# A change to a kernel

A Trainium2 kernel in raw Bass. Each change is traced through the code before it is run; then its result is given, and at the end why.

## The inputs

From the reference program:

~~~python
kernel_name = 'mk_pixart_resid_d1_seqx_r4_2f8f26'
~~~

The reference program's inputs, by name, type and shape:

~~~text
x: float32 [2, 1024, 256]
ctx_1024: float32 [2, 154, 256]
condB_tau: float32 [2]
fside_BxS2_0: float32 [2, 154]
L0_xcond_Wq: float32 [256, 256]
L0_xcond_bq: float32 [256]
L0_xcond_Wk: float32 [256, 256]
L0_xcond_bk: float32 [256]
L0_xcond_Wv: float32 [256, 256]
L0_xcond_bv: float32 [256]
L0_xcond_Wo: float32 [256, 256]
L0_xcond_bo: float32 [256]
L0_ffn_router_w: float32 [256, 8]
L0_ffn_router_b: float32 [8]
L0_ffn_w1: float32 [8, 256, 2048]
L0_ffn_b1: float32 [8, 2048]
L0_ffn_w2: float32 [8, 1024, 256]
L0_ffn_b2: float32 [8, 256]
~~~

## The kernel

This version passes the check below. Parts that the changes do not touch are left out, as marked.

~~~python
from contextlib import ExitStack
import numpy as np
import concourse.bass as bass
from concourse import mybir
ALU = mybir.AluOpType
ACT = mybir.ActivationFunctionType
AX_X = mybir.AxisListType.X
F32 = mybir.dt.float32
BF16 = mybir.dt.bfloat16
I32 = mybir.dt.int32
U32 = mybir.dt.uint32
P = 128
BATCH, SEQ, DIM = 2, 1024, 256
HEADS, HDIM = 16, 16
CTX = 154
CTX_PAD = 160
HEAD_ROWS = 128
REST = CTX - HEAD_ROWS
EXPERTS, HIDDEN = 8, 1024
EPS = 1e-5
SCALE = HDIM ** -0.5
TOKENS = BATCH * SEQ
TILES = TOKENS // P
CHUNK = 512
CHUNKS = TOKENS // CHUNK
TPC = CHUNK // P
KD = DIM // P
GROUPS = HEADS // 4
SLOT_TILES = TOKENS // P + EXPERTS - 1
# ... lines 30 to 35 stand in the diff
SPLIT = len(Q_PARTS) * HDIM
STACK = SPLIT + 3
HEADS_PER_BANK = BANK // CTX
SCORE_BANKS = -(-HEADS // HEADS_PER_BANK)
UNITS_PER_GROUP = 5
UNITS = GROUPS * UNITS_PER_GROUP
# ... lines 42 to 48 stand in the diff
        "ident": np.eye(P),
        "upper": (p[:, None] < p[None, :]) * 1.0,
# ... lines 51 to 62 left out
    at, spans = 0, {}
# ... lines 64 to 68 left out
def build(nc, x, ctx_t, tau, delta, wq, bq, wk, bk, wv, bv, wo, bo, rw, rb, weights, b1, b2, const, ones, out,
          q_parts, k_parts, d_parts, rows):
    ctx = ExitStack()
    early = ExitStack()
    with ctx:
        def sb(name, shape, dt=F32, stack=ctx):
            return stack.enter_context(nc.sbuf_tensor(name, shape, dt))
        def bank(name):
            return ctx.enter_context(nc.psum_tensor(name, [P, BANK], F32))
        def sem(name):
            return ctx.enter_context(nc.semaphore(name))
        consts = sb("consts", [P, CONSTANTS.shape[1]])
        slot_row = sb("slot_row", [P, SLOT_TILES], U32)
        tile_expert = sb("tile_expert", [1, SLOT_TILES], I32)
        def const_of(name):
# ... lines 84 to 111 stand in the diff
        bq_sb = sb("bq_sb", [P, KD], stack=early)
# ... lines 113 to 125 stand in the diff
        rstd1 = sb("rstd1", [P, TILES], stack=early)
        stats2 = sb("stats2", [P, TILES, 6], stack=early)
        mv2 = sb("mv2", [P, TILES, 2], stack=early)
# ... lines 129 to 143 stand in the diff
        onehot_b = sb("onehot_b", [P, TILES, EXPERTS], BF16, early)
        counts = sb("counts", [P, EXPERTS, TILES], stack=early)
# ... lines 146 to 159 left out
        ended = sb("ended", [P, SLOT_TILES, EXPERTS], stack=early)
# ... lines 161 to 184 stand in the diff
        d_stored = sem("d_stored")
        ones_loaded = sem("ones_loaded")
# ... lines 187 to 193 stand in the diff
        pool_ready = sem("pool_ready")
# ... lines 195 to 213 left out
        on_turned = sem("on_turned")
# ... lines 215 to 219 left out
        max_done = sem("max_done")
# ... lines 221 to 223 left out
        st_ready = sem("st_ready")
        probs_ready = sem("probs_ready")
        pv_done = sem("pv_done")
        proj_ready = sem("proj_ready")
# ... lines 228 to 230 left out
        x2t_ready = sem("x2t_ready")
        x2t_copied = sem("x2t_copied")
        logits_ready = sem("logits_ready")
        logits_done = sem("logits_done")
# ... lines 235 to 239 left out
        xin_ready = sem("xin_ready")
        xin_copied = sem("xin_copied")
        y_started = sem("y_started")
        h_ready = sem("h_ready")
# ... lines 244 to 254 stand in the diff
            sp.dma_start(x_sb[:, 0:TPC, :], x[0:CHUNK, :].rearrange("(t p) d -> p t d", p=P)).then_inc(s_x[0], 16)
            sp.dma_start(consts[:, :], const).then_inc(s_consts, 16)
            for dst, src in ((ctx_sb[:, :, :, :].rearrange("p k b s -> p (k b) s"), ctx_t),
# ... lines 258 to 266 left out
            for c in range(1, CHUNKS):
                sp.dma_start(x_sb[:, TPC * c:TPC * (c + 1), :],
                             x[CHUNK * c:CHUNK * (c + 1), :].rearrange("(t p) d -> p t d", p=P)).then_inc(s_x[c], 16)
            sp.dma_start(wo_sb[:, :, :], wo.rearrange("(k p) n -> p k n", p=P)).then_inc(s_out_weights, 16)
# ... lines 271 to 276 stand in the diff
            sp.dma_start(rows[TOKENS:TOKENS + P, :], row_buf[:, 0, :]).then_inc(zeros_stored, 16)
            sp.wait_ge(d_split_done, 1)
            sp.dma_start(d_parts.rearrange("b w s -> b (w s)"),
                         delta_split[:, :, :].rearrange("b w s -> b (w s)")).then_inc(d_stored, 16)
# ... lines 281 to 285 left out
            for b in range(BATCH):
                src = d_parts[b].rearrange("w (o s) -> w o s", o=1).to_broadcast([3, HEADS, CTX])
                sp.dma_start(k_stack[SPLIT:STACK, b, :, 0:CTX], src).then_inc(k_loaded, 16)
            sp.wait_ge(k_stored, 16)
            for b in range(BATCH):
                for n, part in enumerate(K_PARTS):
                    src = k_parts[:, part, CTX_PAD * b:CTX_PAD * b + CTX].rearrange("(h d) s -> d h s", d=HDIM)
                    sp.dma_start(k_stack[HDIM * n:HDIM * (n + 1), b, :, 0:CTX], src).then_inc(k_loaded, 16)
            def regroup_q(c):
# ... lines 295 to 297 left out
                sp.wait_ge(q_stored, 16 * (c + 1))
                if c >= 3:
# ... lines 300 to 340 stand in the diff
            pool.memset(row_buf[:, 0, :], 0.0).then_inc(pool_ready, 1)
            pool.memset(minus_half[:, :], -0.5).then_inc(pool_ready, 1)
            pool.memset(k_stack[:, :, :, CTX:CTX_PAD], 0.0).then_inc(pool_ready, 1)
# ... lines 344 to 358 left out
            def add_bo(c):
# ... lines 360 to 362 left out
                at = x_sb[:, TPC * c:TPC * (c + 1), :]
                pool.tensor_tensor(at, at, bo_sb[:, :].rearrange("p (o n) -> p o n", o=1).to_broadcast([P, TPC, DIM]),
                                   ALU.add).then_inc(x_biased, 1)
            def power2(t):
                pool.wait_ge(ln2_stats, t + 1)
# ... lines 368 to 374 stand in the diff
                    if c + 3 < CHUNKS and i == 8:
# ... lines 376 to 385 stand in the diff
                    pool.wait_ge(y_started, j - GATHERS + 1)
                pool.indirect_dma_start(slot_in[:, j % GATHERS, :], None, rows,
# ... lines 388 to 394 stand in the diff
                pool.tensor_tensor(y_acc[:, j, :], slot_in[:, j % GATHERS, DIM:2 * DIM],
                                   b2_sb[:, bass.ds(expert, 1), :].rearrange("p o n -> p (o n)"),
                                   ALU.add).then_inc(y_started, 1)
# ... lines 398 to 407 left out
        def _(pe):
# ... lines 409 to 444 left out
            def scores(c, i):
# ... lines 446 to 451 left out
                if i == 0:
                    pe.wait_ge(q_loaded[c], 16 * len(Q_PARTS))
                if n >= 2:
                    pe.wait_ge(max_done, n - 1)
# ... lines 456 to 462 stand in the diff
                pe.wait_ge(max_parts, c + 1)
                if c >= 2:
                    pe.wait_ge(x2t_copied, TPC * (c - 1))
# ... lines 466 to 471 left out
            def scores_t(c, u):
# ... lines 473 to 478 left out
                if n >= 2:
                    pe.wait_ge(probs_ready, n - 1)
                g, j = u // UNITS_PER_GROUP, u % UNITS_PER_GROUP - 1
                if j < 0:
# ... lines 483 to 495 stand in the diff
                n = UNITS * c + u
                group = GROUPS * c + u // UNITS_PER_GROUP
# ... lines 498 to 508 left out
                ins.then_inc(pv_done, 1)
# ... lines 510 to 553 stand in the diff
                    if i == 0 and c + 2 < CHUNKS:
# ... lines 555 to 564 left out
                    if c >= 1:
# ... lines 566 to 571 stand in the diff
            pe.matmul(score_ps[1][:, 0:TILES * EXPERTS], ones_b[:, :], hot, start=True, stop=True).then_inc(count_ready, 1)
# ... lines 573 to 577 left out
            experts = [None] * SLOT_TILES
            def load_expert(j):
                experts[j] = pe.value_load(tile_expert[0:1, j:j + 1], min_val=0, max_val=EXPERTS - 1)
            def turn_in(j):
# ... lines 582 to 584 left out
                for k in range(KD):
                    ins = pe.transpose(xin_ps[j % 2][:, P * k:P * (k + 1)], slot_in[:, j % GATHERS, P * k:P * (k + 1)], ident)
                ins.then_inc(xin_ready, 1)
# ... lines 588 to 610 stand in the diff
                                    w_sb[:, bass.ds(buffer + experts[j], 1), at:at + DIM].rearrange("p o n -> p (o n)"),
                                    start=(k == 0), stop=(k == KH - 1))
                ins.then_inc(y_ready, 1)
            pe.wait_ge(routed, 2)
            load_expert(0)
# ... lines 616 to 644 stand in the diff
        def _(act):
# ... lines 646 to 651 left out
            def q_highs(c):
                if c == 0:
                    act.wait_ge(s_q_weights, 32)
                for m in range(KD):
# ... lines 656 to 658 left out
                    act.activation(q_split[:, m, 0, :], work_ps[m][:, :], ACT.Identity,
                                   bias=bq_sb[:, m:m + 1]).then_inc(q_high, 1)
# ... lines 661 to 674 left out
            def copy_o(c, g):
                group = GROUPS * c + g
                act.wait_ge(pv_done, UNITS_PER_GROUP * (group + 1))
                if c >= 2:
                    act.wait_ge(o_turned, TPC * (c - 1))
# ... lines 680 to 698 stand in the diff
                    if i == 0 and c + 2 < CHUNKS:
# ... lines 700 to 706 left out
                    if c >= 1:
# ... lines 708 to 713 stand in the diff
                               ACT.Copy).then_inc(xin_copied, 1)
# ... lines 715 to 745 stand in the diff
            def step(ins):
                ins.then_inc(dve_step, 1)
                count[0] += 1
# ... lines 749 to 827 left out
            def maxes(c, i):
                n = STEPS * c + i
                t, first = i // SCORE_BANKS, HEADS_PER_BANK * (i % SCORE_BANKS)
# ... lines 831 to 835 left out
            def split_max(c):
# ... lines 837 to 839 left out
                split3(row_max[:, c % 2, :, :], max_rest[:, :, :], max_split[:, :, 0, :], max_split[:, :, 1, :],
# ... lines 841 to 878 stand in the diff
                    if c + 1 < CHUNKS:
# ... lines 880 to 882 left out
                    if c >= 1:
                        for at, do in ((OUT_AT, normalise), (OUT_AT + 2, residual), (OUT_AT + 3, norm2),
                                       (OUT_AT + 4, logits_of)):
                            if i >= at and (i - at) % 5 == 0 and (i - at) // 5 < TPC:
                                do(TPC * (c - 1) + (i - at) // 5)
                    if i == 8 and c + 3 < CHUNKS:
# ... lines 889 to 894 stand in the diff
                return ap.rearrange("p (o e) -> p o e", o=1).to_broadcast([P, TILES, EXPERTS])
            dve.wait_ge(logits_done, TILES)
# ... lines 897 to 971 left out
            step(dve.tensor_scalar(row_f[:, 1, :], row_f[:, 1, :], const_of("spare_row"), None, ALU.mult))
# ... lines 973 to 997 stand in the diff
                bias(j, j, 0, j)
# ... lines 999 to 1001 left out
                if j >= 2:
# ... lines 1003 to 1013 stand in the diff
                    else:
# ... lines 1015 to 1018 left out
def kernel(**inputs):
# ... lines 1020 to 1026 left out
    arrays = {
# ... lines 1028 to 1032 left out
        "wk": a["L0_xcond_Wk"].T, "bk": a["L0_xcond_bk"].reshape(KD, P).T,
        "wv": a["L0_xcond_Wv"].T, "bv": a["L0_xcond_bv"],
# ... lines 1035 to 1041 stand in the diff
    }
    nc = _bacc.Bacc("TRN2", target_bir_lowering=False, num_devices=1)
# ... lines 1044 to 1052 left out
    args.append(nc.dram_tensor("rows", (TOKENS + P, 2 * DIM), F32).ap())
# ... lines 1054 to 1056 left out
~~~

## The check

Each version is built for the chip and then run in the instruction-level simulator with its race detector on. The run must end, and the outputs must be finite and agree with the reference within bounds. A version can fail by a data race, a semaphore race, a deadlock, NaN or inf, wrong values, a read of memory that it has not written, or a refusal by the build. The simulator fills memory that was never written with NaN and refuses most reads of bytes that still belong to an earlier tile.

## Change 1, to the kernel above

~~~diff
--- before.py
+++ after.py
@@ -30,6 +30,7 @@
 QUARTERS = 4
 HQ = HIDDEN // QUARTERS
 KH = HQ // P
+HIDDEN_BLOCKS = 2 * KH
 BANK = 512
 Q_PARTS = (0, 0, 1, 1, 0, 2)
 K_PARTS = (0, 1, 0, 1, 2, 0)
@@ -42,7 +43,7 @@
 EXPERT_W = KD * 2 * HQ + KH * DIM
 EARLY_EXPERTS = 2
 OUT_AT = 3
-GATHERS = 3
+GATHERS = 4
 def constants():
     p = np.arange(P)
     parts = {
@@ -84,28 +85,34 @@
             return consts[:, SPANS[name][0]:SPANS[name][1]]
         ident = const_of("ident")
         ident_b = sb("ident_b", [P, P], BF16)[:, :]
+        b1_sb = sb("b1_sb", [P, QUARTERS * EXPERTS, HIDDEN_BLOCKS])
         sb("first_experts", [P, EARLY_EXPERTS * EXPERT_W], stack=early)
-        x_sb = sb("x_sb", [P, TILES, DIM], stack=early)
         q_stack = sb("q_stack", [P, 3, HEADS, CHUNK], BF16, early)
         xn = sb("xn", [P, 2, TPC, DIM], stack=early)
         xn_t = sb("xn_t", [P, KD, CHUNK], stack=early)
         q_split = sb("q_split", [P, KD, 3, CHUNK], BF16, early)
         q_rest = sb("q_rest", [P, KD, CHUNK], stack=early)
         k_stack = sb("k_stack", [P, BATCH, HEADS, CTX_PAD], BF16, early)
-        v_main = sb("v_main", [P, BATCH, HEADS, 32], stack=early)
-        v_rest = sb("v_rest", [P, BATCH, GROUPS, 4, 32], stack=early)
-        v_tmp = sb("v_tmp", [P, BATCH, DIM], stack=early)
         minus_max_sel = sb("minus_max_sel", [P, HEADS, HEAD_ROWS], BF16, early)
         minus_max_rest = sb("minus_max_rest", [P, HEADS, 32], BF16, early)
-        probs = sb("probs", [P, 4, CHUNK], stack=early)
-        attn_t = sb("attn_t", [P, 2, GROUPS, CHUNK], stack=early)
-        inverse = sb("inverse", [P, 2, HEADS], stack=early)
-        attn = sb("attn", [P, 2, DIM], stack=early)
-        attn_nt = sb("attn_nt", [P, 2, KD, P], stack=early)
-        bo_sb = sb("bo_sb", [P, DIM], stack=early)
         wq_sb = sb("wq_sb", [P, KD, DIM], stack=early)
         wk_sb = sb("wk_sb", [P, KD, DIM], stack=early)
         wv_sb = sb("wv_sb", [P, KD, DIM], stack=early)
+        row_max = sb("row_max", [P, 2, TPC, HEADS], stack=early)
+        max_rest = sb("max_rest", [P, TPC, HEADS], stack=early)
+        max_split = sb("max_split", [P, TPC, 3, HEADS], BF16, early)
+        max_t = sb("max_t", [P, 2, CHUNK], BF16, early)
+        v_main = sb("v_main", [P, BATCH, HEADS, 32], stack=early)
+        v_rest = sb("v_rest", [P, BATCH, GROUPS, 4, 32], stack=early)
+        probs = sb("probs", [P, 4, CHUNK], stack=early)
+        x_sb = sb("x_sb", [P, TILES, DIM], stack=early)
+        attn_t = sb("attn_t", [P, 2, GROUPS, CHUNK], stack=early)
+        inverse = sb("inverse", [P, TPC, HEADS], stack=early)
+        attn = sb("attn", [P, TPC, DIM], stack=early)
+        attn_nt = sb("attn_nt", [P, TPC, KD, P], stack=early)
+        row_buf = sb("row_buf", [P, TPC, 2 * DIM], stack=early)
+        x2n_t = sb("x2n_t", [P, TPC, KD, P], stack=early)
+        bo_sb = sb("bo_sb", [P, DIM], stack=early)
         wo_sb = sb("wo_sb", [P, KD, DIM], stack=early)
         rw_sb = sb("rw_sb", [P, KD, EXPERTS], stack=early)
         rb_sb = sb("rb_sb", [P, EXPERTS], stack=early)
@@ -113,13 +120,6 @@
         bk_sb = sb("bk_sb", [P, KD], stack=early)
         bv_sb = sb("bv_sb", [P, DIM], stack=early)
         tau_sb = sb("tau_sb", [P, BATCH], stack=early)
-        ctx_sb = sb("ctx_sb", [P, KD, BATCH, CTX_PAD], stack=early)
-        k_full = sb("k_full", [P, KD, BATCH, CTX_PAD], stack=early)
-        k_rest = sb("k_rest", [P, KD, BATCH * CTX_PAD], stack=early)
-        k_split = sb("k_split", [P, KD, 3, BATCH * CTX_PAD], BF16, early)
-        delta_sb = sb("delta_sb", [BATCH, CTX], stack=early)
-        delta_rest = sb("delta_rest", [BATCH, CTX], stack=early)
-        delta_split = sb("delta_split", [BATCH, 3, CTX], BF16, early)
         stats1 = sb("stats1", [P, TILES, 6], stack=early)
         mv1 = sb("mv1", [P, TILES, 2], stack=early)
         var1 = sb("var1", [P, TILES], stack=early)
@@ -129,15 +129,19 @@
         var2 = sb("var2", [P, TILES], stack=early)
         rstd2 = sb("rstd2", [P, TILES], stack=early)
         minus_half = sb("minus_half", [P, TPC], stack=early)
-        row_max = sb("row_max", [P, 2, TPC, HEADS], stack=early)
-        max_rest = sb("max_rest", [P, TPC, HEADS], stack=early)
-        max_split = sb("max_split", [P, TPC, 3, HEADS], BF16, early)
-        max_t = sb("max_t", [P, 2, CHUNK], BF16, early)
-        row_buf = sb("row_buf", [P, 2, 2 * DIM], stack=early)
-        x2n_t = sb("x2n_t", [P, 2, KD, P], stack=early)
         logits = sb("logits", [P, TILES, EXPERTS], stack=early)
         upper_b = sb("upper_b", [P, P], BF16, early)
         ones_b = sb("ones_b", [P, P], BF16, early)
+        setup = early.enter_context(ExitStack())
+        v_tmp = sb("v_tmp", [P, BATCH, DIM], stack=setup)
+        ctx_sb = sb("ctx_sb", [P, KD, BATCH, CTX_PAD], stack=setup)
+        k_full = sb("k_full", [P, KD, BATCH, CTX_PAD], stack=setup)
+        k_rest = sb("k_rest", [P, KD, BATCH * CTX_PAD], stack=setup)
+        k_split = sb("k_split", [P, KD, 3, BATCH * CTX_PAD], BF16, setup)
+        delta_sb = sb("delta_sb", [BATCH, CTX], stack=setup)
+        delta_rest = sb("delta_rest", [BATCH, CTX], stack=setup)
+        delta_split = sb("delta_split", [BATCH, 3, CTX], BF16, setup)
+        setup.close()
         best = sb("best", [P, TILES], stack=early)
         key = sb("key", [P, TILES, EXPERTS], stack=early)
         onehot = sb("onehot", [P, TILES, EXPERTS], stack=early)
@@ -161,24 +165,24 @@
         expert_f = sb("expert_f", [P, SLOT_TILES], stack=early)
         early.close()
         w_sb = sb("w_sb", [P, 2 * EXPERTS, EXPERT_W])
-        b1_sb = sb("b1_sb", [P, 2 * EXPERTS, 2 * HQ])
         b2_sb = sb("b2_sb", [P, EXPERTS, DIM])
+        slot_in = sb("slot_in", [P, GATHERS, 2 * DIM])
+        w1_now = sb("w1_now", [P, 2, KD, 2 * HQ])
+        hidden = sb("hidden", [P, 2, HIDDEN_BLOCKS, P])
+        gate = sb("gate", [P, 2, KH, P])
+        act_ut = sb("act_ut", [P, 2, KH, P])
         y_acc = sb("y_acc", [P, SLOT_TILES, DIM])
         slot_xt = sb("slot_xt", [P, SLOT_TILES, KD, P])
-        slot_in = sb("slot_in", [P, GATHERS, 2 * DIM])
-        hidden = sb("hidden", [P, 2, 2 * HQ])
-        gate = sb("gate", [P, 2, HQ])
-        act_u = sb("act_u", [P, 2, HQ])
-        act_ut = sb("act_ut", [P, 2, KH, P])
         banks = [bank(f"bank{n}") for n in range(8)]
         score_ps, st_ps, o_ps, work_ps = banks[0:2], banks[2:4], banks[4:6], banks[6:8]
-        h_ps, ut_ps, y_ps, xin_ps = banks[0:2], banks[2:4], banks[4:6], banks[6:8]
+        h_ps, y_ps, xin_ps = banks[0:2], banks[4:6], banks[6:8]
         s_consts = sem("s_consts")
         s_x = [sem(f"s_x{c}") for c in range(CHUNKS)]
         s_q_weights = sem("s_q_weights")
         s_kv_inputs = sem("s_kv_inputs")
         s_out_weights = sem("s_out_weights")
         s_delta = sem("s_delta")
+        s_biases = sem("s_biases")
         s_quarter = [sem(f"s_quarter{q}") for q in range(QUARTERS)]
         quarter_ready = sem("quarter_ready")
         k_stored = sem("k_stored")
@@ -187,7 +191,7 @@
         k_loaded = sem("k_loaded")
         q_stored = sem("q_stored")
         q_loaded = [sem(f"q_loaded{c}") for c in range(CHUNKS)]
-        rows_stored = [sem("rows_stored0"), sem("rows_stored1")]
+        rows_stored = [sem(f"rows_stored{n}") for n in range(TPC)]
         zeros_stored = sem("zeros_stored")
         gathered = [sem(f"gathered{n}") for n in range(GATHERS)]
         s_out = sem("s_out")
@@ -244,11 +248,15 @@
         biased = sem("biased")
         gate_ready = sem("gate_ready")
         u_ready = sem("u_ready")
-        ut_ready = sem("ut_ready")
-        ut_copied = sem("ut_copied")
+        w1_moved = sem("w1_moved")
         y_ready = sem("y_ready")
         y_added = sem("y_added")
         block = ctx.enter_context(nc.Block())
+        def stack_slot(c):
+            return (c + 2) % 3
+        def out_ps(t):
+            n = t % TPC if t >= TILES - TPC else 0
+            return (work_ps, score_ps, st_ps, o_ps)[n]
         STEPS = SCORE_BANKS * TPC
         @block.sync
         def _(sp):
@@ -271,6 +279,7 @@
             sp.dma_start(bo_sb[:, :], bo.rearrange("(o n) -> o n", o=1).to_broadcast([P, DIM])).then_inc(s_out_weights, 16)
             sp.dma_start(rw_sb[:, :, :], rw.rearrange("(k p) n -> p k n", p=P)).then_inc(s_out_weights, 16)
             sp.dma_start(rb_sb[:, :], rb.rearrange("(o n) -> o n", o=1).to_broadcast([P, EXPERTS])).then_inc(s_out_weights, 16)
+            sp.dma_start(b1_sb[:, :, :], b1.rearrange("p (e m) -> p e m", m=HIDDEN_BLOCKS)).then_inc(s_biases, 16)
             for n in range(3):
                 sp.dma_start(q_stack[SPLIT:STACK, n, :, :].rearrange("p h s -> p (h s)"), ones).then_inc(ones_loaded, 16)
             sp.wait_ge(pool_ready, 1)
@@ -300,41 +309,41 @@
                     sp.wait_ge(st_ready, UNITS * (c - 2))
                 for n, part in enumerate(Q_PARTS):
                     src = q_parts[c][:, part, :].rearrange("(h d) s -> d h s", d=HDIM)
-                    sp.dma_start(q_stack[HDIM * n:HDIM * (n + 1), c % 3, :, :], src).then_inc(q_loaded[c], 16)
+                    sp.dma_start(q_stack[HDIM * n:HDIM * (n + 1), stack_slot(c), :, :], src).then_inc(q_loaded[c], 16)
             def store_rows(t):
                 sp.wait_ge(ln2_done, t + 1)
-                sp.dma_start(rows[P * t:P * (t + 1), :], row_buf[:, t % 2, :]).then_inc(rows_stored[t % 2], 16)
+                sp.dma_start(rows[P * t:P * (t + 1), :], row_buf[:, t % TPC, :]).then_inc(rows_stored[t % TPC], 16)
             def load_experts(q, first, last):
                 for e in range(first, last):
                     sp.dma_start(w_sb[:, (q % 2) * EXPERTS + e, :], weights[q, :, e, :]).then_inc(s_quarter[q], 16)
             regroup_q(0)
-            for c in range(-1, CHUNKS + 1):
+            for c in range(-1, CHUNKS):
                 if c + 2 < CHUNKS:
                     regroup_q(c + 2)
                 if c == -1:
                     load_experts(0, 0, EARLY_EXPERTS)
+                if c == CHUNKS - 1:
+                    sp.wait_ge(st_ready, UNITS * c)
+                    load_experts(0, EARLY_EXPERTS, EXPERTS - 1)
                 if c >= 1:
                     for t in range(TPC):
                         store_rows(TPC * (c - 1) + t)
-            sp.wait_ge(logits_done, TILES)
-            for n in range(2):
-                sp.wait_ge(rows_stored[n], 16 * TILES // 2)
-            load_experts(0, EARLY_EXPERTS, EXPERTS)
-            def load_b1(q):
-                src = b1[q].rearrange("(o n) -> o n", o=1).to_broadcast([P, EXPERTS * 2 * HQ])
-                at = (q % 2) * EXPERTS
-                sp.dma_start(b1_sb[:, at:at + EXPERTS, :].rearrange("p e n -> p (e n)"), src).then_inc(s_quarter[q], 16)
-            load_b1(0)
+            sp.wait_ge(st_ready, UNITS * CHUNKS)
+            load_experts(0, EXPERTS - 1, EXPERTS)
+            for t in range(TILES - TPC, TILES):
+                store_rows(t)
+            sp.wait_ge(pv_done, UNITS * CHUNKS)
             sp.dma_start(b2_sb[:, :, :].rearrange("p e n -> p (e n)"),
-                         b2.rearrange("(o n) -> o n", o=1).to_broadcast([P, EXPERTS * DIM])).then_inc(s_quarter[0], 16)
-            load_b1(1)
-            load_experts(1, 0, EXPERTS)
+                         b2.rearrange("(o n) -> o n", o=1).to_broadcast([P, EXPERTS * DIM])).then_inc(s_biases, 16)
             for q in range(QUARTERS):
+                if q == 1:
+                    for e in range(EXPERTS):
+                        sp.wait_ge(xin_ready, 2 * e + 2)
+                        load_experts(q, e, e + 1)
                 if q >= 2:
                     sp.wait_ge(y_ready, SLOT_TILES * (q - 1))
-                    load_b1(q)
                     load_experts(q, 0, EXPERTS)
-                sp.wait_ge(s_quarter[q], 16 * (EXPERTS + 1 + (q == 0)))
+                sp.wait_ge(s_quarter[q], 16 * EXPERTS)
                 sp.sem_inc(quarter_ready, 1)
         @block.gpsimd
         def _(pool):
@@ -368,7 +377,7 @@
                 power(var2, rstd2, mv2, t, 1, rstd2_done)
             power1(0)
             power1(1)
-            for c in range(-1, CHUNKS + 1):
+            for c in range(-1, CHUNKS):
                 for i in range(STEPS):
                     if c >= 1 and i >= OUT_AT + 2 and (i - OUT_AT - 2) % 5 == 0 and (i - OUT_AT - 2) // 5 < TPC:
                         power2(TPC * (c - 1) + (i - OUT_AT - 2) // 5)
@@ -376,10 +385,12 @@
                         power1(c + 3)
                     if 0 <= c + 1 < CHUNKS and i == 12:
                         add_bo(c + 1)
+            for t in range(TILES - TPC, TILES):
+                power2(t)
             pool.wait_ge(routed, 2)
             pool.wait_ge(zeros_stored, 16)
-            for n in range(2):
-                pool.wait_ge(rows_stored[n], 16 * TILES // 2)
+            for n in range(TPC):
+                pool.wait_ge(rows_stored[n], 16 * CHUNKS)
             def gather(j):
                 if j >= GATHERS:
                     pool.wait_ge(xin_ready, j - GATHERS + 1)
@@ -388,7 +399,7 @@
                                         bass.IndirectOffsetOnAxis(slot_row[:, j:j + 1], 0)).then_inc(gathered[j % GATHERS], 16)
             for j in range(GATHERS):
                 gather(j)
-            pool.wait_ge(quarter_ready, 1)
+            pool.wait_ge(s_biases, 32)
             for j in range(SLOT_TILES):
                 expert = pool.value_load(tile_expert[0:1, j:j + 1], min_val=0, max_val=EXPERTS - 1)
                 pool.wait_ge(gathered[j % GATHERS], 16 * (j // GATHERS + 1))
@@ -456,7 +467,7 @@
                 t, first = i // SCORE_BANKS, HEADS_PER_BANK * (i % SCORE_BANKS)
                 for h in range(first, min(first + HEADS_PER_BANK, HEADS)):
                     at = CTX * (h - first)
-                    ins = pe.matmul(score_ps[n % 2][:, at:at + CTX], q_stack[0:STACK, c % 3, h, P * t:P * (t + 1)],
+                    ins = pe.matmul(score_ps[n % 2][:, at:at + CTX], q_stack[0:STACK, stack_slot(c), h, P * t:P * (t + 1)],
                                     k_stack[0:STACK, c // 2, h, 0:CTX], start=True, stop=True)
                 ins.then_inc(score_ready, 1)
             def turn_max(c):
@@ -483,13 +494,13 @@
                     for j in range(4):
                         h = 4 * g + j
                         o = st_ps[n % 2][32 * j:32 * j + 32, :]
-                        pe.matmul(o, k_stack[0:STACK, c // 2, h, HEAD_ROWS:CTX_PAD], q_stack[0:STACK, c % 3, h, :],
+                        pe.matmul(o, k_stack[0:STACK, c // 2, h, HEAD_ROWS:CTX_PAD], q_stack[0:STACK, stack_slot(c), h, :],
                                   start=True, stop=False)
                         ins = pe.matmul(o, minus_max_rest[:, h, :], max_t[:, c % 2, :], start=False, stop=True)
                 else:
                     h = 4 * g + j
                     pe.matmul(st_ps[n % 2][:, :], k_stack[0:STACK, c // 2, h, 0:HEAD_ROWS],
-                              q_stack[0:STACK, c % 3, h, :], start=True, stop=False)
+                              q_stack[0:STACK, stack_slot(c), h, :], start=True, stop=False)
                     ins = pe.matmul(st_ps[n % 2][:, :], minus_max_sel[:, h, :], max_t[:, c % 2, :], start=False, stop=True)
                 ins.then_inc(st_ready, 1)
             def values(c, u):
@@ -510,44 +521,47 @@
             def turn_o(t):
                 c = t // TPC
                 pe.wait_ge(o_copied, GROUPS * (c + 1))
-                if t >= 1:
+                if 1 <= t <= TILES - TPC:
                     pe.wait_ge(logits_done, t)
+                if c == CHUNKS - 1:
+                    pe.wait_ge(max_done, STEPS * CHUNKS)
+                    pe.wait_ge(probs_ready, UNITS * CHUNKS)
                 pe.wait_ge(q_rest_done, KD * min(c + 4, CHUNKS))
                 for g in range(GROUPS):
-                    ins = pe.transpose(work_ps[0][:, P * g:P * (g + 1)],
+                    ins = pe.transpose(out_ps(t)[0][:, P * g:P * (g + 1)],
                                        attn_t[:, c % 2, g, P * (t % TPC):P * (t % TPC + 1)], ident)
                 ins.then_inc(o_turned, 1)
             def turn_on(t):
                 pe.wait_ge(on_ready, t + 1)
-                if t >= 1:
+                if 1 <= t <= TILES - TPC:
                     pe.wait_ge(x2t_copied, t)
                 pe.wait_ge(mt_copied, min(t // TPC + 2, CHUNKS))
                 for k in range(KD):
-                    ins = pe.transpose(work_ps[1][:, P * k:P * (k + 1)], attn[:, t % 2, P * k:P * (k + 1)], ident)
+                    ins = pe.transpose(out_ps(t)[1][:, P * k:P * (k + 1)], attn[:, t % TPC, P * k:P * (k + 1)], ident)
                 ins.then_inc(on_turned, 1)
             def project_out(t):
                 pe.wait_ge(on_copied, t + 1)
                 if t == 0:
                     pe.wait_ge(s_out_weights, 64)
                 for k in range(KD):
-                    ins = pe.matmul(work_ps[0][:, 0:DIM], attn_nt[:, t % 2, k, :], wo_sb[:, k, :],
+                    ins = pe.matmul(out_ps(t)[0][:, 0:DIM], attn_nt[:, t % TPC, k, :], wo_sb[:, k, :],
                                     start=(k == 0), stop=(k == KD - 1))
                 ins.then_inc(proj_ready, 1)
             def turn_x2(t):
                 pe.wait_ge(ln2_done, t + 1)
                 for k in range(KD):
-                    ins = pe.transpose(work_ps[1][:, P * k:P * (k + 1)], row_buf[:, t % 2, P * k:P * (k + 1)], ident)
+                    ins = pe.transpose(out_ps(t)[1][:, P * k:P * (k + 1)], row_buf[:, t % TPC, P * k:P * (k + 1)], ident)
                 ins.then_inc(x2t_ready, 1)
             def route(t):
                 pe.wait_ge(x2t_copied, t + 1)
                 pe.wait_ge(x2_done, t + 1)
                 for k in range(KD):
-                    ins = pe.matmul(work_ps[0][:, 0:EXPERTS], x2n_t[:, t % 2, k, :], rw_sb[:, k, :],
+                    ins = pe.matmul(out_ps(t)[0][:, 0:EXPERTS], x2n_t[:, t % TPC, k, :], rw_sb[:, k, :],
                                     start=(k == 0), stop=(k == KD - 1))
                 ins.then_inc(logits_ready, 1)
             turn_x(0)
             project_q(0)
-            for c in range(-1, CHUNKS + 1):
+            for c in range(-1, CHUNKS):
                 for i in range(STEPS):
                     if i == 0 and 0 <= c < CHUNKS:
                         turn_max(c)
@@ -566,6 +580,9 @@
                         for at, step in enumerate((turn_o, turn_on, project_out, turn_x2, route), OUT_AT):
                             if i >= at and (i - at) % 5 == 0 and (i - at) // 5 < TPC:
                                 step(TPC * (c - 1) + (i - at) // 5)
+            for step in (turn_o, turn_on, project_out, turn_x2, route):
+                for t in range(TILES - TPC, TILES):
+                    step(t)
             pe.wait_ge(onehot_done, 1)
             hot = onehot_b[:, :, :].rearrange("p t e -> p (t e)")
             pe.matmul(score_ps[0][:, 0:TILES * EXPERTS], upper_b[:, :], hot, start=True, stop=True).then_inc(count_ready, 1)
@@ -588,23 +605,17 @@
             def wait_bank(used, n, j, known):
                 if known is None or known + j > 1 or (j == 0 and known > 0):
                     pe.wait_ge(used, n if j == 0 else n - 1)
-            def up(n, j, buffer, known=None):
+            def up(n, j, known=None):
                 wait_bank(biased, n, j, known)
-                for k in range(KD):
-                    at = k * 2 * HQ
-                    ins = pe.matmul(h_ps[j % 2][:, :], slot_xt[:, j, k, :],
-                                    w_sb[:, bass.ds(buffer + experts[j], 1), at:at + 2 * HQ].rearrange("p o n -> p (o n)"),
-                                    start=(k == 0), stop=(k == KD - 1))
+                pe.wait_ge(w1_moved, n + 1)
+                for m in range(HIDDEN_BLOCKS):
+                    for k in range(KD):
+                        ins = pe.matmul(h_ps[j % 2][:, P * m:P * (m + 1)], w1_now[:, j % 2, k, P * m:P * (m + 1)],
+                                        slot_xt[:, j, k, :], start=(k == 0), stop=(k == KD - 1))
                 ins.then_inc(h_ready, 1)
-            def turn_u(n, j, known=None):
-                wait_bank(ut_copied, n, j, known)
-                pe.wait_ge(u_ready, n + 1)
-                for k in range(KH):
-                    ins = pe.transpose(ut_ps[j % 2][:, P * k:P * (k + 1)], act_u[:, j % 2, P * k:P * (k + 1)], ident)
-                ins.then_inc(ut_ready, 1)
             def down(n, j, buffer, known=None):
                 wait_bank(y_added, n, j, known)
-                pe.wait_ge(ut_copied, n + 1)
+                pe.wait_ge(u_ready, n + 1)
                 for k in range(KH):
                     at = KD * 2 * HQ + k * DIM
                     ins = pe.matmul(y_ps[j % 2][:, 0:DIM], act_ut[:, j % 2, k, :],
@@ -616,29 +627,22 @@
             turn_in(0)
             turn_in(1)
             for j in range(SLOT_TILES):
-                if j == 0:
-                    pe.wait_ge(quarter_ready, 1)
                 pe.wait_ge(xin_copied, j + 1)
-                up(j, j, 0, j)
+                up(j, j, j)
                 if j + 1 < SLOT_TILES:
                     load_expert(j + 1)
                 if j + 2 < SLOT_TILES:
                     turn_in(j + 2)
-                if j >= 1:
-                    turn_u(j - 1, j - 1, j - 1)
                 if j >= 2:
                     down(j - 2, j - 2, 0, j - 2)
             with pe.Fori(1, QUARTERS, 1) as q:
                 buffer = pe.snap((q % 2) * EXPERTS)
                 other = pe.snap(((q + 1) % 2) * EXPERTS)
-                pe.wait_ge(quarter_ready, q + 1)
                 for j in range(SLOT_TILES):
                     n = SLOT_TILES * q + j
-                    up(n, j, buffer)
-                    turn_u(n - 1, (j - 1) % SLOT_TILES)
+                    up(n, j)
                     down(n - 2, (j - 2) % SLOT_TILES, buffer if j >= 2 else other)
             n = SLOT_TILES * QUARTERS
-            turn_u(n - 1, SLOT_TILES - 1, n)
             for back in (2, 1):
                 down(n - back, SLOT_TILES - back, ((QUARTERS - 1) % 2) * EXPERTS, n)
         @block.scalar
@@ -680,19 +684,19 @@
                 act.activation(attn_t[:, c % 2, g, :], o_ps[group % 2][:, :], ACT.Copy).then_inc(o_copied, 1)
             def copy_on(t):
                 act.wait_ge(on_turned, t + 1)
-                if t >= 2:
-                    act.wait_ge(proj_ready, t - 1)
-                act.activation(attn_nt[:, t % 2, :, :].rearrange("p k n -> p (k n)"), work_ps[1][:, 0:DIM],
+                if t >= TPC:
+                    act.wait_ge(proj_ready, t - TPC + 1)
+                act.activation(attn_nt[:, t % TPC, :, :].rearrange("p k n -> p (k n)"), out_ps(t)[1][:, 0:DIM],
                                ACT.Copy).then_inc(on_copied, 1)
             def copy_x2(t):
                 act.wait_ge(x2t_ready, t + 1)
-                if t >= 2:
-                    act.wait_ge(logits_ready, t - 1)
-                act.activation(x2n_t[:, t % 2, :, :].rearrange("p k n -> p (k n)"), work_ps[1][:, 0:DIM],
+                if t >= TPC:
+                    act.wait_ge(logits_ready, t - TPC + 1)
+                act.activation(x2n_t[:, t % TPC, :, :].rearrange("p k n -> p (k n)"), out_ps(t)[1][:, 0:DIM],
                                ACT.Copy).then_inc(x2t_copied, 1)
             copy_xt(0)
             q_highs(0)
-            for c in range(-1, CHUNKS + 1):
+            for c in range(-1, CHUNKS):
                 for i in range(STEPS):
                     if i == 0 and 0 <= c < CHUNKS:
                         copy_max(c)
@@ -708,6 +712,9 @@
                         for at, copy in ((OUT_AT + 1, copy_on), (OUT_AT + 3, copy_x2)):
                             if i >= at and (i - at) % 5 == 0 and (i - at) // 5 < TPC:
                                 copy(TPC * (c - 1) + (i - at) // 5)
+            for copy in (copy_on, copy_x2):
+                for t in range(TILES - TPC, TILES):
+                    copy(t)
             def copy_in(j):
                 act.wait_ge(xin_ready, j + 1)
                 act.activation(slot_xt[:, j, :, :].rearrange("p k n -> p (k n)"), xin_ps[j % 2][:, 0:DIM],
@@ -715,31 +722,40 @@
             def wait_slot(used, n, j, known):
                 if known is None or known + j > 1 or (j == 0 and known > 0):
                     act.wait_ge(used, n if j == 0 else n - 1)
+            def move_w1(n, j, buffer, known=None):
+                wait_slot(h_ready, n, j, known)
+                act.activation(w1_now[:, j % 2, :, :].rearrange("p k n -> p (k n)"),
+                               w_sb[:, bass.ds(buffer + experts[j], 1), 0:KD * 2 * HQ].rearrange("p o n -> p (o n)"),
+                               ACT.Copy).then_inc(w1_moved, 1)
             def gates(n, j, known=None):
                 wait_slot(u_ready, n, j, known)
                 act.wait_ge(biased, n + 1)
-                act.activation(gate[:, j % 2, :], hidden[:, j % 2, HQ:2 * HQ], ACT.Sigmoid).then_inc(gate_ready, 1)
-            def copy_u(n, j, known=None):
-                wait_slot(y_ready, n, j, known)
-                act.wait_ge(ut_ready, n + 1)
-                act.activation(act_ut[:, j % 2, :, :].rearrange("p k n -> p (k n)"), ut_ps[j % 2][:, 0:HQ],
-                               ACT.Copy).then_inc(ut_copied, 1)
+                act.activation(gate[:, j % 2, :, :], hidden[:, j % 2, KH:2 * KH, :], ACT.Sigmoid).then_inc(gate_ready, 1)
+            def load_expert(j):
+                experts[j] = act.value_load(tile_expert[0:1, j:j + 1], min_val=0, max_val=EXPERTS - 1)
+            experts = [None] * SLOT_TILES
             act.wait_ge(routed, 2)
+            load_expert(0)
+            act.wait_ge(quarter_ready, 1)
+            move_w1(0, 0, 0, 0)
             copy_in(0)
             copy_in(1)
             for j in range(SLOT_TILES):
+                if j + 1 < SLOT_TILES:
+                    load_expert(j + 1)
+                    move_w1(j + 1, j + 1, 0, j + 1)
                 if j + 2 < SLOT_TILES:
                     copy_in(j + 2)
                 gates(j, j, j)
-                if j >= 1:
-                    copy_u(j - 1, j - 1, j - 1)
             with act.Fori(1, QUARTERS, 1) as q:
+                buffer = act.snap((q % 2) * EXPERTS)
+                act.wait_ge(quarter_ready, q + 1)
                 for j in range(SLOT_TILES):
                     n = SLOT_TILES * q + j
-                    gates(n, j)
-                    copy_u(n - 1, (j - 1) % SLOT_TILES)
-            n = SLOT_TILES * QUARTERS
-            copy_u(n - 1, SLOT_TILES - 1, n)
+                    move_w1(n, j, buffer)
+                    if j >= 1:
+                        gates(n - 1, j - 1)
+                gates(SLOT_TILES * q + SLOT_TILES - 1, SLOT_TILES - 1)
         @block.vector
         def _(dve):
             count = [0]
@@ -841,38 +857,38 @@
                        max_split[:, :, 2, :], max_parts)
             def normalise(t):
                 dve.wait_ge(o_turned, t + 1)
-                o = work_ps[0][:, :].rearrange("p (h n) -> p h n", n=32)
-                step(dve.reciprocal(inverse[:, t % 2, :], o[:, :, HDIM]))
+                o = out_ps(t)[0][:, :].rearrange("p (h n) -> p h n", n=32)
+                step(dve.reciprocal(inverse[:, t % TPC, :], o[:, :, HDIM]))
                 settle()
-                if t >= 2:
-                    dve.wait_ge(on_turned, t - 1)
-                dve.tensor_tensor(attn[:, t % 2, :].rearrange("p (h d) -> p h d", d=HDIM), o[:, :, 0:HDIM],
-                                  inverse[:, t % 2, :].rearrange("p (h o) -> p h o", o=1).to_broadcast([P, HEADS, HDIM]),
+                if t >= TPC:
+                    dve.wait_ge(on_turned, t - TPC + 1)
+                dve.tensor_tensor(attn[:, t % TPC, :].rearrange("p (h d) -> p h d", d=HDIM), o[:, :, 0:HDIM],
+                                  inverse[:, t % TPC, :].rearrange("p (h o) -> p h o", o=1).to_broadcast([P, HEADS, HDIM]),
                                   ALU.mult).then_inc(on_ready, 1)
             def residual(t):
                 dve.wait_ge(proj_ready, t + 1)
                 if t == 0:
                     dve.wait_ge(zeros_stored, 16)
                 dve.wait_ge(x_biased, t // TPC + 1)
-                if t >= 2:
-                    dve.wait_ge(rows_stored[t % 2], 16 * (t // 2))
-                    dve.wait_ge(x2t_ready, t - 1)
-                dve.tensor_tensor(row_buf[:, t % 2, DIM:2 * DIM], work_ps[0][:, 0:DIM], x_sb[:, t, :],
+                if t >= TPC:
+                    dve.wait_ge(rows_stored[t % TPC], 16 * (t // TPC))
+                    dve.wait_ge(x2t_ready, t - TPC + 1)
+                dve.tensor_tensor(row_buf[:, t % TPC, DIM:2 * DIM], out_ps(t)[0][:, 0:DIM], x_sb[:, t, :],
                                   ALU.add).then_inc(x2_done, 1)
                 dve.wait_ge(x2_done, t + 1)
-                step(dve.bn_stats(stats2[:, t, :], row_buf[:, t % 2, DIM:2 * DIM]))
+                step(dve.bn_stats(stats2[:, t, :], row_buf[:, t % TPC, DIM:2 * DIM]))
                 settle()
                 dve.bn_aggr(mv2[:, t, :], stats2[:, t, :]).then_inc(ln2_stats, 1)
             def norm2(t):
                 dve.wait_ge(rstd2_done, t + 1)
-                dve.tensor_scalar(row_buf[:, t % 2, 0:DIM], row_buf[:, t % 2, DIM:2 * DIM], mv2[:, t, 0:1],
+                dve.tensor_scalar(row_buf[:, t % TPC, 0:DIM], row_buf[:, t % TPC, DIM:2 * DIM], mv2[:, t, 0:1],
                                   rstd2[:, t:t + 1], ALU.subtract, ALU.mult).then_inc(ln2_done, 1)
             def logits_of(t):
                 dve.wait_ge(logits_ready, t + 1)
                 if t == 0:
                     dve.wait_ge(s_out_weights, 64)
-                dve.tensor_tensor(logits[:, t, :], work_ps[0][:, 0:EXPERTS], rb_sb[:, :], ALU.add).then_inc(logits_done, 1)
-            for c in range(-1, CHUNKS + 1):
+                dve.tensor_tensor(logits[:, t, :], out_ps(t)[0][:, 0:EXPERTS], rb_sb[:, :], ALU.add).then_inc(logits_done, 1)
+            for c in range(-1, CHUNKS):
                 for i in range(STEPS):
                     if i == 2 and c + 2 < CHUNKS:
                         rest_of_q(c + 2)
@@ -889,6 +905,9 @@
                         stats1_of(c + 3)
                     if i == 10 and c + 3 < CHUNKS:
                         norm1(c + 3)
+            for do in (normalise, residual, norm2, logits_of):
+                for t in range(TILES - TPC, TILES):
+                    do(t)
             def wide_e(ap):
                 return ap.rearrange("p (t o) -> p t o", o=1).to_broadcast([P, TILES, EXPERTS])
             def row_e(ap):
@@ -973,25 +992,25 @@
             settle()
             dve.tensor_tensor(slot_row[:, :], row_f[:, 0, :], row_f[:, 1, :], ALU.add).then_inc(routed, 1)
             experts = [None] * SLOT_TILES
-            def bias(n, j, buffer, known=None):
+            def bias(n, j, first, known=None):
                 if known is None or known + j > 1 or (j == 0 and known > 0):
                     dve.wait_ge(u_ready, n if j == 0 else n - 1)
                 dve.wait_ge(h_ready, n + 1)
-                dve.tensor_tensor(hidden[:, j % 2, :], h_ps[j % 2][:, :],
-                                  b1_sb[:, bass.ds(buffer + experts[j], 1), :].rearrange("p o n -> p (o n)"),
-                                  ALU.add).then_inc(biased, 1)
+                b1_now = b1_sb[:, bass.ds(first + experts[j], 1), :].rearrange("p o (m n) -> p (o m) n", n=1)
+                dve.tensor_tensor(hidden[:, j % 2, :, :], h_ps[j % 2][:, :].rearrange("p (m n) -> p m n", n=P),
+                                  b1_now.to_broadcast([P, HIDDEN_BLOCKS, P]), ALU.add).then_inc(biased, 1)
             def gated(n, j, known=None):
                 if known is None or known + j > 1 or (j == 0 and known > 0):
-                    dve.wait_ge(ut_ready, n if j == 0 else n - 1)
+                    dve.wait_ge(y_ready, n if j == 0 else n - 1)
                 dve.wait_ge(gate_ready, n + 1)
-                dve.tensor_tensor(act_u[:, j % 2, :], hidden[:, j % 2, 0:HQ], gate[:, j % 2, :],
+                dve.tensor_tensor(act_ut[:, j % 2, :, :], hidden[:, j % 2, 0:KH, :], gate[:, j % 2, :, :],
                                   ALU.mult).then_inc(u_ready, 1)
             def add_y(n, j, known=None):
                 dve.wait_ge(y_ready, n + 1)
                 if known is not None and known < SLOT_TILES:
                     dve.wait_ge(y_started, j + 1)
                 dve.tensor_tensor(y_acc[:, j, :], y_ps[j % 2][:, 0:DIM], y_acc[:, j, :], ALU.add).then_inc(y_added, 1)
-            dve.wait_ge(quarter_ready, 1)
+            dve.wait_ge(s_biases, 32)
             dve.wait_ge(routed, 2)
             experts[0] = dve.value_load(tile_expert[0:1, 0:1], min_val=0, max_val=EXPERTS - 1)
             for j in range(SLOT_TILES):
@@ -1003,11 +1022,10 @@
                     add_y(j - 2, j - 2, j - 2)
             dve.wait_ge(y_started, SLOT_TILES)
             with dve.Fori(1, QUARTERS, 1) as q:
-                buffer = dve.snap((q % 2) * EXPERTS)
-                dve.wait_ge(quarter_ready, q + 1)
+                first = dve.snap(q * EXPERTS)
                 for j in range(SLOT_TILES):
                     n = SLOT_TILES * q + j
-                    bias(n, j, buffer)
+                    bias(n, j, first)
                     gated(n, j)
                     if j >= 2:
                         add_y(n - 2, j - 2)
@@ -1035,7 +1053,7 @@
         "wo": a["L0_xcond_Wo"].T, "bo": a["L0_xcond_bo"],
         "rw": a["L0_ffn_router_w"], "rb": a["L0_ffn_router_b"],
         "weights": np.concatenate([w1.reshape(QUARTERS, P, EXPERTS, -1), w2.reshape(QUARTERS, P, EXPERTS, -1)], axis=3),
-        "b1": a["L0_ffn_b1"].reshape(EXPERTS, 2, QUARTERS, HQ).transpose(2, 0, 1, 3).reshape(QUARTERS, -1),
+        "b1": a["L0_ffn_b1"].reshape(EXPERTS, 2, QUARTERS, KH, P).transpose(4, 2, 0, 1, 3).reshape(P, -1),
         "b2": a["L0_ffn_b2"].reshape(-1),
         "const": CONSTANTS,
         "ones": np.ones((STACK - SPLIT, HEADS * CHUNK), mybir.dt.np(BF16)),
~~~

### Trace

1. Diff hunks in order.
- Constants: HIDDEN_BLOCKS = 4 (HQ = 256, KH = 2), and GATHERS goes from 3 to 4.
- Allocation: the early buffers are reordered. Output-stage buffers get TPC = 4 slots, a `setup` stack closes before `best`, `b1_sb` becomes persistent, and the late buffers change.
- Semaphores: s_biases and w1_moved are new, ut_* are gone, and rows_stored has four entries.
- Helpers: `stack_slot` and `out_ps`.
- SP: early expert loads, a b1 layout load, and quarter 1 paced by xin_ready.
- Pool, PE, ACT, DVE: the c = CHUNKS trip becomes a tail. `up` writes transposed hidden blocks, ACT copies w1, and turn_u/copy_u are removed.
- Host: b1 is transposed to [P, 128].

2. Byte map, from the early base. first_experts ends at 12288, q_stack 61440, xn 69632, xn_t 73728, q_split 79872, q_rest 83968, k_stack 94208, minus_max_sel 98304, minus_max_rest 99328, wq/wk/wv 105472, row_max 105984, max_rest 106240, max_split 106624, max_t 108672, v_main 112768, v_rest 116864, probs 125056, x_sb 141440, attn_t 157824, row_buf 174464, x2n_t 178560. The setup stack ends near 200.8 KB. Late: w_sb 98304, b2_sb 106496, slot_in 114688, w1_now 122880, hidden 126976, gate 129024, act_ut 131072, y_acc 154624, slot_xt 178176. Against the roughly 208 KiB usable (212992 B), about 12 KB remains for the constants and small persistent buffers.

3. Do experts 2..6 land on a live q_stack? Their bytes are 12288..43008, inside slots 0 and 1 (12288..45056). `stack_slot` gives 2, 0, 1, 2 for chunks 0..3. `sp.wait_ge(st_ready, UNITS * c)` at c = 3 is 60, so chunk 2's scores_t are done, and its plain scores precede them on PE, whose matmuls complete in program order by the Trainium skill's TensorE page. Chunk 3 sits in slot 2, from 45056. Expert 7 (43008..49152) touches slot 2, and waits for st_ready 80. Regrouping chunk 3 into slot 2 waits st_ready 20, which retires chunk 0. No overlap is live.

4. b2 covers 98304..106496, which holds minus_max_rest, the projection weights, row_max, max_rest and the head of max_split. `sp.wait_ge(pv_done, UNITS * CHUNKS)` is 80; the last values step follows every scores_t and turn_max(3), which waits max_parts 4. These readers are retired.

5. The remaining late tenants (slot_in, w1_now, hidden, gate, act_ut, y_acc, slot_xt) are first written after `routed` 2. DVE's routing follows logits_done 16 and PE's count matmuls, so probs, x_sb, attn_t and x2n_t are finished. row_buf's stores are ordered by Pool's waits rows_stored[n] >= 64: tiles n, n+4, n+8, n+12 give 4 × 16. Quarter 1 writes 49152..98304 only after xin_ready 2, also past routing.

6. `setup.close()` lets best, key and the following buffers reuse v_tmp through delta_split. The key work comes after `dve.wait_ge(logits_done, TILES)`; K and V preparation is upstream of every score. The exact setup stores and some overlaid routing buffers are in left-out lines, so nothing is inferred from them.

7. Output tail banks: tiles 12..15 use work, score, st and o pairs. turn_o waits logits_done 12 for tile 12, o_copied 16 for the o banks, max_done 24 × 4 = 96 for the score banks, and probs_ready 80 for the st banks. turn_on also waits mt_copied 4. Within a tile, project_out overwrites bank [0] after on_copied, which follows on_ready from DVE's read. turn_x2 overwrites bank [1] after project_out saw on_copied. route waits x2_done and x2t_copied. Every reader of a bank is gone before PE returns to it.

8. Could the tail deadlock? DVE does normalise 12..15 on o_turned 13..16. ACT copy_on needs proj_ready 9..12, already reached. residual(12) needs rows_stored[0] >= 48: tiles 0, 4, 8; tile 8 is stored in SP's c = 3 trip. SP's wait for st_ready 80 depends only on PE's main loop. Pool's power2 tail answers ln2_stats. No edge runs back.

9. Four-slot reuse: attn waits on_turned t-3, attn_nt proj_ready t-3, x2n_t logits_ready t-3, and row_buf rows_stored plus x2t_ready t-3. At t = 4 each demands tile 0's consumer. The zero row occupies slot 0 only, and t = 0 waits zeros_stored.

10. Expert values: `up` computes w1 block transposed times slot_xt, giving [hidden, token], K = N = 128, four blocks in one 2 KiB bank. Does each `start` wipe earlier blocks? It clears bits over the bank, not data, by the Trainium skill's PSUM page; each block finishes both k before the next starts. Bias index q*8+e with m = half*KH+kh matches transpose(4,2,0,1,3). Blocks 0..1 are u and 2..3 gate, as before. act_ut is already the lhsT for `down`, so the dropped transpose is not missed.

11. w1_now reuse: at quarter 0, move_w1(j+1) waits h_ready j, so up(j-1) released that slot. At n = 23, j = 0 reuses slot 0 from n = 22 and waits h_ready 23. At n = 24, it waits 23, covering n = 22 although n = 22 is in the other slot; n = 21 was the needed one. act_ut: gated(23) waits y_ready 23, and gated(24) waits 23, covering down(21).

12. Quarter seam order. DVE gated(23) needs down(22), which PE issues after up(24). up(24) needs biased 23 and w1_moved 25. ACT issues move(24) before gates(23), and move(24) needs h_ready 23. down(22) needs u_ready 23 and y_added 21, both from quarter 0. PE's down(23) then waits y_added 23; the else branch's body is left out, but the earlier loop already depended on it. The chain advances.

13. Removed quarter_ready waits on PE and DVE: does `down` read unloaded weights? u_ready follows gated, biased, h_ready, `pe.wait_ge(w1_moved, n + 1)` and ACT's quarter_ready wait, so the whole quarter has landed. SP overwrites with y_ready 23 for q = 2 and 46 for q = 3, retiring both downs and moves. Quarter 1's pacing peaks at xin_ready 16 of 23. s_quarter reaches 128, and s_biases' only wait is its full total of 32.

14. Operand legality: ACT copies SBUF to SBUF with a register offset, the form PE already used; its experts come from value_load after routed 2. DVE's bias has one PSUM input and a [P,4,1] broadcast. `first = dve.snap(q * EXPERTS)` reaches 24, plus 7 is 31 of 32. Whether the builder knows q's upper bound is not printed; the true range is inside.

15. Weighing: no race, cycle or unwritten read survives on printed lines. The riskiest new access is the early load of experts 2..6 over q_stack, closed by `sp.wait_ge(st_ready, UNITS * c)` together with `return (c + 2) % 3`. A residual risk lies in the unseen routing buffers and in the range check on q * EXPERTS. The forecast is a pass.

Verdict before the run: it passes the check (chance of passing: 82 in 100).

### Result

The version passed the check.

## Why change 1 passed

A near version failed with a data race:

~~~text
RaceCondition: Single-core race (core 0)
READ(q_stack) without proper synchronization with prior op WRITE(w_sb) that updates s_quarter0 to 48, but this READ only waited on s_quarter0 >= 32. The prior op is SDMA packets on HWDGE queue of SP (qSPDynamicHW) engines 0,1,2,3,4,5,6,7,8,9,10,11,12,13,14,15 (#77 on engine 0).
Prior Instruction I-153 :  SP DMACopy wait:S[st_ready]>=60 out=[dt.float32@w_sb_set+3072:[[24576, 128], [1, 1536]]] in=[dt.float32@in_weights_dram_set+3072:[[12288, 128], [1, 1536]]] queue=qSPDynamicHW mode=Copy oob_is_err=True cce_op=AluOpType.bypass single_packet=False ant_dge_precooked=True  update:S[s_quarter0]+=16
[cut]
~~~

From that version to this one (the hunks that bear on the fault; 16 others are left out):

~~~diff
--- before.py
+++ after.py
@@ -253,4 +253,9 @@
         y_added = sem("y_added")
         block = ctx.enter_context(nc.Block())
+        def stack_slot(c):
+            return (c + 2) % 3
+        def out_ps(t):
+            n = t % TPC if t >= TILES - TPC else 0
+            return (work_ps, score_ps, st_ps, o_ps)[n]
         STEPS = SCORE_BANKS * TPC
         @block.sync
@@ -305,5 +310,5 @@
                 for n, part in enumerate(Q_PARTS):
                     src = q_parts[c][:, part, :].rearrange("(h d) s -> d h s", d=HDIM)
-                    sp.dma_start(q_stack[HDIM * n:HDIM * (n + 1), c % 3, :, :], src).then_inc(q_loaded[c], 16)
+                    sp.dma_start(q_stack[HDIM * n:HDIM * (n + 1), stack_slot(c), :, :], src).then_inc(q_loaded[c], 16)
             def store_rows(t):
                 sp.wait_ge(ln2_done, t + 1)
@@ -460,5 +468,5 @@
                 for h in range(first, min(first + HEADS_PER_BANK, HEADS)):
                     at = CTX * (h - first)
-                    ins = pe.matmul(score_ps[n % 2][:, at:at + CTX], q_stack[0:STACK, c % 3, h, P * t:P * (t + 1)],
+                    ins = pe.matmul(score_ps[n % 2][:, at:at + CTX], q_stack[0:STACK, stack_slot(c), h, P * t:P * (t + 1)],
                                     k_stack[0:STACK, c // 2, h, 0:CTX], start=True, stop=True)
                 ins.then_inc(score_ready, 1)
@@ -487,5 +495,5 @@
                         h = 4 * g + j
                         o = st_ps[n % 2][32 * j:32 * j + 32, :]
-                        pe.matmul(o, k_stack[0:STACK, c // 2, h, HEAD_ROWS:CTX_PAD], q_stack[0:STACK, c % 3, h, :],
+                        pe.matmul(o, k_stack[0:STACK, c // 2, h, HEAD_ROWS:CTX_PAD], q_stack[0:STACK, stack_slot(c), h, :],
                                   start=True, stop=False)
                         ins = pe.matmul(o, minus_max_rest[:, h, :], max_t[:, c % 2, :], start=False, stop=True)
@@ -493,5 +501,5 @@
                     h = 4 * g + j
                     pe.matmul(st_ps[n % 2][:, :], k_stack[0:STACK, c // 2, h, 0:HEAD_ROWS],
-                              q_stack[0:STACK, c % 3, h, :], start=True, stop=False)
+                              q_stack[0:STACK, stack_slot(c), h, :], start=True, stop=False)
                     ins = pe.matmul(st_ps[n % 2][:, :], minus_max_sel[:, h, :], max_t[:, c % 2, :], start=False, stop=True)
                 ins.then_inc(st_ready, 1)
~~~

The easiest place to break is the early load of experts 2 to 6 over `q_stack`. An expert takes 1536 × 4 = 6144 bytes, so from the start of `first_experts` those loads cover 12288 to 43008. Slots 0 and 1 of `q_stack` cover 12288 to 45056. The load waits only for `sp.wait_ge(st_ready, UNITS * c)`, which is 60 at c = 3: chunk 2's transposed scores are done, chunk 3's are not.

`return (c + 2) % 3` puts chunks 0 to 3 in slots 2, 0, 1, 2. Chunk 3 therefore lies from 45056 up, and the load cannot reach it. Expert 7, at 43008 to 49152, does reach slot 2 and waits for `UNITS * CHUNKS`, 80.

The near version used `c % 3`, which puts chunk 3 in slot 0. Its message names I-153, waiting `st_ready` >= 60 and writing at `w_sb_set+3072`. That is element 2 × 1536, expert 2, at byte 12288. The third increment takes `s_quarter0` to 48. The reader is cut from the message; it is likely a TensorE read of chunk 3. The rule, from the message, is that a read of those bytes must be ordered with that write. The same wait stands in the passing kernel, where the slot map protects it.

On a chip. No chip run of this version is shown, and a pass in the simulator leaves that open.

The trace in hindsight. The forecast was right. Step 3 decided it, with the byte ranges and the slot map.

Step 13, "`s_biases`' only wait", is false: there are two, `pool.wait_ge(s_biases, 32)` and `dve.wait_ge(s_biases, 32)`, both for the total of 32.

Step 8, "depends only on PE's main loop", is false as an only: that loop itself waits on other engines, as in `pe.wait_ge(probs_ready, n - 1)`. The chain still advanced.

Step 6's "K and V preparation is upstream of every score" is not shown for V: the printed matmul in `scores` reads only `q_stack` and `k_stack`. Step 6 also left open the setup stores and some routing buffers in left-out lines, and step 12 rested on a left-out else body. The run met no race or deadlock there. Step 14's doubt about the range of `q * EXPERTS` is settled for this build, and the space estimate of step 2 held.

To carry over. When a load is moved early over a rotating buffer, compute which slot the still-live chunk occupies and compare its byte range with each load's range at the semaphore value waited for.
